# A change to a kernel

A Trainium2 kernel in Tile for eight cores. Each change is traced through the code before it is run; then its result is given, and at the end why.

## The inputs

From the reference program:

~~~python
kernel_name = 'mk_adj_preln_d1_adj_r2_12b02e'
~~~

The reference program's inputs, by name, type and shape, before any split over the cores:

~~~text
x: bfloat16 [8, 1024, 256]
adj: bfloat16 [8, 1024, 1024]
L0_gnn_W1: bfloat16 [512, 256]
L0_gnn_b1: bfloat16 [512]
L0_gnn_gamma: bfloat16 [512]
L0_gnn_beta: bfloat16 [512]
L0_gnn_W2: bfloat16 [256, 512]
L0_gnn_b2: bfloat16 [256]
~~~

## The kernel

This version passes the check below.

~~~python
from concourse import bass, mybir
import concourse.tile as tile
from concourse.masks import make_identity
from concourse.libnrt import get_dma_mask_from_physical, logical_to_physical_core_id, PhysicalAddress
F32 = mybir.dt.float32
BF16 = mybir.dt.bfloat16
I32 = mybir.dt.int32
ACT = mybir.ActivationFunctionType
OP = mybir.AluOpType
ENG = mybir.EngineType
MESH = ("core_a", "core_b", "hbm")
P = 128
KB = 8
D = 256
HID = 512
EPS = 1e-5
TINY = 1.1754944e-38
def input_shard_spec():
    return {"x": (MESH, None, None), "adj": (MESH, None, None)}
def kernel(tc, ins, outs):
    nc = tc.nc
    x, adj = ins["x"], ins["adj"]
    W1, b1 = ins["L0_gnn_W1"], ins["L0_gnn_b1"]
    gamma, beta = ins["L0_gnn_gamma"], ins["L0_gnn_beta"]
    W2, b2 = ins["L0_gnn_W2"], ins["L0_gnn_b2"]
    out = outs[0]
    out_v = out.rearrange("r (k p) d -> p r k d", p=P)
    pe, dve, act, pool = nc.tensor, nc.vector, nc.scalar, nc.gpsimd
    with (
        tc.sbuf_pool(name="sb", bufs=1) as sb,
        tc.sbuf_pool(name="wk", bufs=3) as wk,
        tc.psum_pool(name="ps", bufs=1) as ps,
    ):
        every = [sb.tile([P, 8, D], BF16, name=f"every{k}") for k in range(KB)]
        y = [sb.tile([P, D], BF16, name=f"y{k}") for k in range(KB)]
        x_sb = sb.tile([P, KB, D], BF16, name="x_sb")
        adj_sb = [sb.tile([P, KB, D], BF16, name=f"adj{q}") for q in range(4)]
        x_v = x[0].rearrange("(k p) d -> p k d", p=P)
        adj_v = adj[0].rearrange("(k p) e -> p k e", p=P)
        b1_sb = sb.tile([4, P], BF16, name="b1_sb")
        gamma_b = sb.tile([P, HID], BF16, name="gamma_b")
        w2_sb = sb.tile([P, 2, HID], BF16, name="w2_sb")
        wrow = sb.tile([P, 1024], BF16, name="wrow")
        beta_b = sb.tile([P, HID], BF16, name="beta_b")
        b2_b = sb.tile([P, D], BF16, name="b2_b")
        ident = sb.tile([P, P], BF16, name="ident")
        ones = sb.tile([P, 1], BF16, name="ones")
        epsc = sb.tile([P, 1], F32, name="epsc")
        junkw = sb.tile([P, 512], BF16, name="junkw")
        h_sb = sb.tile([P, KB, D + 8], BF16, name="h_sb")
        mv = sb.tile([P, KB, 2], F32, name="mv")
        rs = sb.tile([P, KB], F32, name="rs")
        nmr = sb.tile([P, KB], F32, name="nmr")
        H = sb.tile([P, KB, 1024], BF16, name="H")
        HT = sb.tile([P, KB, 1024], BF16, name="HT")
        deg = sb.tile([P, KB], F32, name="deg")
        Be = sb.tile([P, KB], F32, name="Be")
        m1 = sb.tile([P, KB, D], BF16, name="m1")
        Ds = sb.tile([P, KB], F32, name="Ds")
        Dr = sb.tile([P, KB], F32, name="Dr")
        Dn = sb.tile([P, KB], F32, name="Dn")
        Dnh = sb.tile([P, KB], BF16, name="Dnh")
        Dnb = sb.tile([P, 1024], F32, name="Dnb")
        vec = sb.tile([P, 4], F32, name="vec")
        w1t = sb.tile([P, 2, HID], BF16, name="w1t")
        w2g = sb.tile([P, 2, HID], BF16, name="w2g")
        w2n = sb.tile([P, 2, HID], BF16, name="w2n")
        wsum = sb.tile([P, 2], F32, name="wsum")
        wmean = sb.tile([P, 2], F32, name="wmean")
        w2c = sb.tile([P, 4, D], BF16, name="w2c")
        vcol = sb.tile([P, 2], F32, name="vcol")
        vch = sb.tile([P, 2], BF16, name="vch")
        v_b = sb.tile([P, D], F32, name="v_b")
        base = sb.tile([P, KB, D], F32, name="base")
        xb = sb.tile([P, KB, D], F32, name="xb")
        tT = sb.tile([P, 2, 1024], BF16, name="tT")
        rT = sb.tile([P, 4, 1024], BF16, name="rT")
        r2T = sb.tile([P, 4, 1024], BF16, name="r2T")
        xw2 = sb.tile([P, KB, D], BF16, name="xw2")
        mean = sb.tile([P, KB], F32, name="mean")
        var = sb.tile([P, KB], F32, name="var")
        rstd = sb.tile([P, KB], F32, name="rstd")
        m2 = sb.tile([P, KB, D], BF16, name="m2")
        Hb = lambda k, e: H[:, k, e * P : (e + 1) * P]
        b1c = lambda hb: vec[:, hb : hb + 1]
        def acc(shape, name, dt=F32):
            return ps.tile(shape, dt, name=name, tag="acc", bufs=6)
        def side(shape, name, dt=F32):
            return ps.tile(shape, dt, name=name, tag="side", bufs=2)
        def load(eng, t, src):
            eng.dma_start(out=t, in_=src)
        def bn(k):
            st = wk.tile([P, 6], F32, name="bst")
            dve.bn_stats(st[:], x_sb[:, k, :])
            return st
        def aggr(k, st):
            dve.bn_aggr(mv[:, k, :], st[:])
        def ln_root(g):
            ks = slice(g * 2, g * 2 + 2)
            act.activation(rs[:, ks], mv[:, ks, 1], ACT.Sqrt, bias=epsc[:])
        def ln_coef(g):
            ks = slice(g * 2, g * 2 + 2)
            dve.reciprocal(rs[:, ks], rs[:, ks])
            dve.scalar_tensor_tensor(nmr[:, ks], mv[:, ks, 0], -1.0, rs[:, ks], OP.mult, OP.mult)
        def norm_act(k):
            act.activation(h_sb[:, k, 0:D], x_sb[:, k, :], ACT.Relu, bias=nmr[:, k : k + 1], scale=rs[:, k : k + 1])
        def norm_dve(k):
            dve.tensor_scalar(h_sb[:, k, 0:D], x_sb[:, k, :], rs[:, k : k + 1], nmr[:, k : k + 1], OP.mult, OP.add)
            dve.tensor_scalar(h_sb[:, k, 0:D], h_sb[:, k, 0:D], 0.0, None, OP.max)
        def compare(q):
            dve.tensor_scalar(H[:, :, q * D : (q + 1) * D], adj_sb[q][:], 0.0, None, OP.not_equal)
        def transpose_load(g):
            c, e = g // 2 * 512, g % 2 * 4
            nc.sync.dma_start_transpose(out=HT[:, e : e + 4, c : c + 512], in_=adj[0, c : c + 512, e * P : (e + 4) * P])
        def transpose_compare(g):
            c, e = g // 2 * 512, g % 2 * 4
            dve.tensor_scalar(HT[:, e : e + 4, c : c + 512], HT[:, e : e + 4, c : c + 512], 0.0, None, OP.not_equal)
        sps = {}
        def s_mm(e, lo, hi):
            if lo == 0:
                sps[e] = acc([P, D + 1], "sp")
            for k in range(lo, hi):
                pe.matmul(sps[e][:], lhsT=Hb(k, e), rhs=h_sb[:, k, 0 : D + 1], start=k == 0, stop=k == KB - 1)
        def s_out(e):
            dve.tensor_scalar(deg[:, e : e + 1], sps[e][:, D : D + 1], 1.0, None, OP.max)
            dve.reciprocal(Be[:, e : e + 1], deg[:, e : e + 1])
            act.activation(m1[:, e, :], sps[e][:, 0:D], ACT.Copy, scale=Be[:, e : e + 1])
        def d_row(k):
            junk = wk.tile([P, 1024], BF16, name="djunk")
            dve.scalar_tensor_tensor(junk[:], H[:, k, :], 1.0, wrow[:], OP.mult, OP.mult, accum_out=Ds[:, k : k + 1])
        tps = {}
        def t_mm(ch, db, lo, hi):
            if lo == 0:
                tps[ch, db] = acc([P, 512], "tps")
            for e in range(lo, hi):
                pe.matmul(tps[ch, db][:], lhsT=m1[:, e, db * P : (db + 1) * P], rhs=HT[:, e, ch * 512 : (ch + 1) * 512], start=e == 0, stop=e == KB - 1)
        def t_out(ch, db):
            cs = slice(ch * 512, (ch + 1) * 512)
            dve.tensor_tensor(tT[:, db, cs], tps[ch, db][:], Dnb[:, cs], OP.mult)
        def dn_row(g):
            dps = side([P, 512], "dps")
            for j in range(4):
                k = g * 4 + j
                pe.matmul(dps[:, j * P : (j + 1) * P], lhsT=Dnh[:, k : k + 1].to_broadcast([P, P]), rhs=ident[:], start=j == 0, stop=j == 3)
            act.copy(Dnb[:, g * 512 : (g + 1) * 512], dps[:])
        def r_group(ch, hb):
            cs = slice(ch * 512, (ch + 1) * 512)
            rps = acc([P, 512], "rps")
            for db in range(2):
                pe.matmul(rps[:], lhsT=w1t[:, db, hb * P : (hb + 1) * P], rhs=tT[:, db, cs], start=db == 0, stop=db == 1)
            act.activation(rT[:, hb, cs], rps[:], ACT.Relu, bias=b1c(hb))
            dve.tensor_tensor(r2T[:, hb, cs], rT[:, hb, cs], rT[:, hb, cs], OP.mult)
        def stats(ch):
            ks = slice(ch * 4, ch * 4 + 4)
            stat = side([P, 2, 4], "stat")
            for q, src in ((0, rT), (1, r2T)):
                for j in range(4):
                    k = ch * 4 + j
                    for hb in range(4):
                        pe.matmul(stat[:, q, j : j + 1], lhsT=src[:, hb, k * P : (k + 1) * P], rhs=ones[:], start=q == 0 and j == 0 and hb == 0, stop=q == 1 and j == 3 and hb == 3)
            dve.tensor_scalar(mean[:, ks], stat[:, 0, :], 1.0 / HID, None, OP.mult)
            dve.tensor_tensor(var[:, ks], mean[:, ks], mean[:, ks], OP.mult)
            dve.scalar_tensor_tensor(var[:, ks], stat[:, 1, :], 1.0 / HID, var[:, ks], OP.mult, OP.subtract)
            dve.tensor_scalar(var[:, ks], var[:, ks], 0.0, None, OP.max)
            act.activation(rstd[:, ks], var[:, ks], ACT.Sqrt, bias=epsc[:])
            dve.reciprocal(rstd[:, ks], rstd[:, ks])
        def xw2_mm(k):
            xps = acc([P, D], "xps")
            for hb in range(4):
                pe.matmul(xps[:], lhsT=rT[:, hb, k * P : (k + 1) * P], rhs=w2c[:, hb, :], start=hb == 0, stop=hb == 3)
            return xps
        def xw2_out(k, xps):
            if k % 2 == 0:
                act.activation(xw2[:, k, :], xps[:], ACT.Copy, scale=rstd[:, k : k + 1])
            else:
                dve.tensor_scalar(xw2[:, k, :], xps[:], rstd[:, k : k + 1], None, OP.mult)
        mps = {}
        def m_mm(e, lo, hi):
            if lo == 0:
                mps[e] = (side if e == 1 else acc)([P, D], "mps")
            for k in range(lo, hi):
                pe.matmul(mps[e][:], lhsT=Hb(k, e), rhs=xw2[:, k, :], start=k == 0, stop=k == KB - 1)
        def m_out(e):
            dve.scalar_tensor_tensor(m2[:, e, :], mps[e][:], Be[:, e : e + 1], v_b[:], OP.mult, OP.add)
        with tc.manual_schedule(engines={ENG.SP, ENG.PE, ENG.DVE, ENG.Activation, ENG.Pool}):
            row = lambda v, n: v.rearrange("(o d) -> o d", o=1).to_broadcast([P, n])
            load(nc.sync, x_sb[:, 0:2, :], x_v[:, 0:2, :])
            load(nc.sync, x_sb[:, 2:4, :], x_v[:, 2:4, :])
            load(nc.sync, adj_sb[0][:], adj_v[:, :, 0:D])
            load(nc.sync, x_sb[:, 4:8, :], x_v[:, 4:8, :])
            load(nc.sync, adj_sb[1][:], adj_v[:, :, D : 2 * D])
            load(nc.sync, wrow[:], adj[0, 0:1, :].to_broadcast([P, 1024]))
            for q in range(2, 4):
                load(nc.sync, adj_sb[q][:], adj_v[:, :, q * D : (q + 1) * D])
            for g in range(4):
                transpose_load(g)
            load(nc.sync, w2_sb[:], W2.rearrange("(a p) d -> p a d", p=P))
            load(nc.sync, gamma_b[:], row(gamma, HID))
            load(nc.sync, b1_sb[:], b1.rearrange("(a p) -> a p", p=P))
            nc.sync.dma_start_transpose(out=w1t[:], in_=W1[:, :])
            load(nc.sync, beta_b[:], row(beta, HID))
            load(nc.sync, b2_b[:], row(b2, D))
            dve.memset(junkw[:], 0.0)
            dve.memset(epsc[:], EPS)
            act.activation(rstd[:, 0:1], epsc[:], ACT.Sqrt, bias=epsc[:])
            make_identity(nc, ident[:])
            pool.memset(h_sb[:, :, D : D + 1], 1.0)
            pool.memset(ones[:], 1.0)
            wps = acc([P, 512], "wps")
            for i in range(11):
                pe.matmul(wps[:], lhsT=junkw[:, 0:P], rhs=junkw[:], start=True, stop=True)
            st = {}
            st[0], st[1] = bn(0), bn(1)
            aggr(0, st[0])
            aggr(1, st[1])
            ln_root(0)
            st[2], st[3] = bn(2), bn(3)
            ln_coef(0)
            norm_act(0)
            aggr(2, st[2])
            aggr(3, st[3])
            ln_root(1)
            norm_act(1)
            compare(0)
            ln_coef(1)
            norm_act(2)
            norm_act(3)
            st[4], st[5] = bn(4), bn(5)
            aggr(4, st[4])
            aggr(5, st[5])
            ln_root(2)
            st[6], st[7] = bn(6), bn(7)
            ln_coef(2)
            norm_act(4)
            aggr(6, st[6])
            aggr(7, st[7])
            ln_root(3)
            norm_act(5)
            compare(1)
            ln_coef(3)
            norm_dve(6)
            norm_dve(7)
            for e in range(4):
                s_mm(e, 0, 4)
            for e in range(4):
                s_mm(e, 4, KB)
            compare(2)
            s_out(0)
            s_out(1)
            compare(3)
            s_out(2)
            s_out(3)
            for e in range(4, KB):
                s_mm(e, 0, KB)
                d_row(e - 4)
                s_out(e)
                if e == 4:
                    transpose_compare(0)
                if e == 6:
                    transpose_compare(1)
            dprod = []
            for k in range(5, KB):
                t = sb.tile([P, 1024], BF16, name=f"dprod{k}")
                pool.tensor_tensor(t[:], H[:, k, :], wrow[:], OP.mult)
                dprod.append(t)
            for k in range(4, 5):
                d_row(k)
            for k in range(5, KB):
                t = dprod[k - 5]
                act.activation(t[:], t[:], ACT.Copy, accum_out=Ds[:, k : k + 1])
            t_mm(0, 0, 0, 7)
            t_mm(0, 1, 0, 7)
            t_mm(0, 0, 7, 8)
            t_mm(0, 1, 7, 8)
            transpose_compare(2)
            transpose_compare(3)
            vps = acc([P, 4], "vps", BF16)
            pe.transpose(vps[:], b1_sb[:], ident[0:4, 0:4])
            act.copy(vec[:], vps[:])
            dve.tensor_scalar(Dr[:], Ds[:], TINY, None, OP.max)
            dve.reciprocal(Dr[:], Dr[:])
            dve.scalar_tensor_tensor(Dn[:], Ds[:], 0.0, Dr[:], OP.is_gt, OP.mult)
            dve.tensor_copy(Dnh[:], Dn[:])
            for a in range(2):
                dve.scalar_tensor_tensor(w2g[:, a, :], w2_sb[:, a, :], 1.0, gamma_b[:], OP.mult, OP.mult, accum_out=wsum[:, a : a + 1])
            dve.tensor_scalar(wmean[:], wsum[:], 1.0 / HID, None, OP.mult)
            for a in range(2):
                dve.tensor_scalar(w2n[:, a, :], w2g[:, a, :], wmean[:, a : a + 1], None, OP.subtract)
                nc.sync.dma_start_transpose(out=w2c[:, :, a * P : (a + 1) * P], in_=w2n[:, a, :])
            t_mm(1, 0, 0, KB)
            dn_row(0)
            dn_row(1)
            t_out(0, 0)
            t_out(0, 1)
            t_mm(1, 1, 0, KB)
            t_out(1, 0)
            t_out(1, 1)
            for a in range(2):
                t = sb.tile([P, HID], F32, name=f"vprod{a}")
                pool.tensor_tensor(t[:], w2_sb[:, a, :], beta_b[:], OP.mult)
                act.activation(t[:], t[:], ACT.Copy, accum_out=vcol[:, a : a + 1])
            act.copy(vch[:], vcol[:])
            pool.tensor_tensor(xb[:], x_sb[:], b2_b[:].unsqueeze(1).to_broadcast([P, KB, D]), OP.add)
            pool.tensor_tensor(base[:], xb[:], h_sb[:, :, 0:D], OP.add)
            for hb in range(4):
                r_group(0, hb)
            r_group(1, 0)
            r_group(1, 1)
            stats(0)
            r_group(1, 2)
            r_group(1, 3)
            for k in range(4):
                xw2_out(k, xw2_mm(k))
            stats(1)
            for k in range(4, 8):
                xw2_out(k, xw2_mm(k))
            m_mm(0, 0, 4)
            vps2 = side([P, D], "vps2")
            for a in range(2):
                pe.matmul(vps2[:, a * P : (a + 1) * P], lhsT=vch[:, a : a + 1].to_broadcast([P, P]), rhs=ident[:], start=a == 0, stop=a == 1)
            act.copy(v_b[:], vps2[:])
            m_mm(1, 0, 4)
            m_mm(2, 0, 4)
            for e in range(3):
                m_mm(e, 4, 8)
                m_out(e)
            for e in range(3, KB):
                m_mm(e, 0, KB)
                m_out(e)
            for k in range(KB):
                yps = acc([P, D], "yps")
                for e in range(KB):
                    pe.matmul(yps[:], lhsT=HT[:, e, k * P : (k + 1) * P], rhs=m2[:, e, :], start=e == 0, stop=e == KB - 1)
                dve.scalar_tensor_tensor(y[k][:], yps[:], Dn[:, k : k + 1], base[:, k, :], OP.mult, OP.add)
        with tc.collective(replica_groups=[list(range(8))], shared_outs=[t[:] for t in every], sems=KB) as cc:
            for arm in tc.SwitchCoreId([ENG.Pool, ENG.SP], n=256):
                rank = arm.logical % 8
                src = int(arm) % 128
                dst = logical_to_physical_core_id(arm.logical - rank, arm.node_id_4, trn_type="TRN2")
                if rank == 0:
                    cc.wait_entry_barrier(synchronizes=[t[:] for t in every])
                    inc = 0
                    for r in range(1, 8):
                        other = logical_to_physical_core_id(arm.logical + r, arm.node_id_4, trn_type="TRN2")
                        inc += get_dma_mask_from_physical(other, dst).bit_count()
                    for k in range(2):
                        nc.sync.dma_start(out=out_v[:, 0, k, :], in_=y[k][:])
                    for k in range(KB):
                        if k >= 2:
                            nc.sync.dma_start(out=out_v[:, 0, k, :], in_=y[k][:])
                        cc.wait_inc(cc.sems[k], inc, acquire=[every[k][:]])
                        nc.sync.dma_start(out=out_v[:, 1:8, k, :], in_=every[k][:, 1:8, :])
                else:
                    pa = PhysicalAddress.from_phys(dst, node_id=arm.node_id_4)
                    mask = get_dma_mask_from_physical(src, dst)
                    for k in range(KB):
                        cc.remote_dma(
                            every[k][:, rank, :], y[k][:], remote_sem=cc.sems[k],
                            pid=pa.pnc, routing_id=pa.rid, dma_engine_mask=mask,
                        )
~~~

## The check

Each version is built for the chip and then run in the instruction-level simulator with its race detector on. The run must end, and the outputs must be finite and agree with the reference within bounds. A version can fail by a data race, a semaphore race, a deadlock, NaN or inf, wrong values, a read of memory that it has not written, or a refusal by the build. The simulator fills memory that was never written with NaN and refuses most reads of bytes that still belong to an earlier tile. Tile gives a tile its slot at its first write; tiles of one tag take their slots in the order in which the code first writes them, while other ready work may be reordered; a deadlock over slots is found when the kernel is built.

## Change 1, to the kernel above

~~~diff
--- before.py
+++ after.py
@@ -45,7 +45,6 @@
         b2_b = sb.tile([P, D], BF16, name="b2_b")
         ident = sb.tile([P, P], BF16, name="ident")
         ones = sb.tile([P, 1], BF16, name="ones")
-        epsc = sb.tile([P, 1], F32, name="epsc")
         junkw = sb.tile([P, 512], BF16, name="junkw")
         h_sb = sb.tile([P, KB, D + 8], BF16, name="h_sb")
         mv = sb.tile([P, KB, 2], F32, name="mv")
@@ -61,12 +60,16 @@
         Dn = sb.tile([P, KB], F32, name="Dn")
         Dnh = sb.tile([P, KB], BF16, name="Dnh")
         Dnb = sb.tile([P, 1024], F32, name="Dnb")
+        Dc = sb.tile([P, 2, KB], F32, name="Dc")
+        rows = sb.tile([1, 3, HID], BF16, name="rows")
+        orow = sb.tile([1, P], BF16, name="orow")
+        dprod = sb.tile([P, KB, 1024], BF16, name="dprod")
+        nwmean = sb.tile([P, 2], F32, name="nwmean")
         vec = sb.tile([P, 4], F32, name="vec")
         w1t = sb.tile([P, 2, HID], BF16, name="w1t")
         w2g = sb.tile([P, 2, HID], BF16, name="w2g")
         w2n = sb.tile([P, 2, HID], BF16, name="w2n")
         wsum = sb.tile([P, 2], F32, name="wsum")
-        wmean = sb.tile([P, 2], F32, name="wmean")
         w2c = sb.tile([P, 4, D], BF16, name="w2c")
         vcol = sb.tile([P, 2], F32, name="vcol")
         vch = sb.tile([P, 2], BF16, name="vch")
@@ -95,13 +98,10 @@
             return st
         def aggr(k, st):
             dve.bn_aggr(mv[:, k, :], st[:])
-        def ln_root(g):
-            ks = slice(g * 2, g * 2 + 2)
-            act.activation(rs[:, ks], mv[:, ks, 1], ACT.Sqrt, bias=epsc[:])
-        def ln_coef(g):
-            ks = slice(g * 2, g * 2 + 2)
-            dve.reciprocal(rs[:, ks], rs[:, ks])
-            dve.scalar_tensor_tensor(nmr[:, ks], mv[:, ks, 0], -1.0, rs[:, ks], OP.mult, OP.mult)
+        def ln_rstd(lo, hi):
+            pool.tensor_scalar(rs[:, lo:hi], mv[:, lo:hi, 1], EPS, -0.5, OP.add, OP.pow)
+        def ln_bias(lo, hi):
+            pool.scalar_tensor_tensor(nmr[:, lo:hi], mv[:, lo:hi, 0], -1.0, rs[:, lo:hi], OP.mult, OP.mult)
         def norm_act(k):
             act.activation(h_sb[:, k, 0:D], x_sb[:, k, :], ACT.Relu, bias=nmr[:, k : k + 1], scale=rs[:, k : k + 1])
         def norm_dve(k):
@@ -126,8 +126,11 @@
             dve.reciprocal(Be[:, e : e + 1], deg[:, e : e + 1])
             act.activation(m1[:, e, :], sps[e][:, 0:D], ACT.Copy, scale=Be[:, e : e + 1])
         def d_row(k):
-            junk = wk.tile([P, 1024], BF16, name="djunk")
-            dve.scalar_tensor_tensor(junk[:], H[:, k, :], 1.0, wrow[:], OP.mult, OP.mult, accum_out=Ds[:, k : k + 1])
+            dve.scalar_tensor_tensor(dprod[:, k, :], H[:, k, :], 1.0, wrow[:], OP.mult, OP.mult, accum_out=Dc[:, 0, k : k + 1])
+        def d_prod(eng, k, lo=0, hi=1024):
+            eng.tensor_tensor(dprod[:, k, lo:hi], H[:, k, lo:hi], wrow[:, lo:hi], OP.mult)
+        def d_sum(k, lo=0, hi=1024):
+            act.activation(dprod[:, k, lo:hi], dprod[:, k, lo:hi], ACT.Copy, accum_out=Dc[:, lo // 512, k : k + 1])
         tps = {}
         def t_mm(ch, db, lo, hi):
             if lo == 0:
@@ -137,12 +140,12 @@
         def t_out(ch, db):
             cs = slice(ch * 512, (ch + 1) * 512)
             dve.tensor_tensor(tT[:, db, cs], tps[ch, db][:], Dnb[:, cs], OP.mult)
-        def dn_row(g):
+        def dn_row(ch):
             dps = side([P, 512], "dps")
             for j in range(4):
-                k = g * 4 + j
+                k = ch * 4 + j
                 pe.matmul(dps[:, j * P : (j + 1) * P], lhsT=Dnh[:, k : k + 1].to_broadcast([P, P]), rhs=ident[:], start=j == 0, stop=j == 3)
-            act.copy(Dnb[:, g * 512 : (g + 1) * 512], dps[:])
+            act.copy(Dnb[:, ch * 512 : (ch + 1) * 512], dps[:])
         def r_group(ch, hb):
             cs = slice(ch * 512, (ch + 1) * 512)
             rps = acc([P, 512], "rps")
@@ -161,9 +164,8 @@
             dve.tensor_scalar(mean[:, ks], stat[:, 0, :], 1.0 / HID, None, OP.mult)
             dve.tensor_tensor(var[:, ks], mean[:, ks], mean[:, ks], OP.mult)
             dve.scalar_tensor_tensor(var[:, ks], stat[:, 1, :], 1.0 / HID, var[:, ks], OP.mult, OP.subtract)
-            dve.tensor_scalar(var[:, ks], var[:, ks], 0.0, None, OP.max)
-            act.activation(rstd[:, ks], var[:, ks], ACT.Sqrt, bias=epsc[:])
-            dve.reciprocal(rstd[:, ks], rstd[:, ks])
+            dve.tensor_scalar(var[:, ks], var[:, ks], 0.0, EPS, OP.max, OP.add)
+            pool.tensor_scalar(rstd[:, ks], var[:, ks], -0.5, None, OP.pow)
         def xw2_mm(k):
             xps = acc([P, D], "xps")
             for hb in range(4):
@@ -183,123 +185,153 @@
         def m_out(e):
             dve.scalar_tensor_tensor(m2[:, e, :], mps[e][:], Be[:, e : e + 1], v_b[:], OP.mult, OP.add)
         with tc.manual_schedule(engines={ENG.SP, ENG.PE, ENG.DVE, ENG.Activation, ENG.Pool}):
-            row = lambda v, n: v.rearrange("(o d) -> o d", o=1).to_broadcast([P, n])
+            row = lambda v: v.rearrange("(o d) -> o d", o=1)
             load(nc.sync, x_sb[:, 0:2, :], x_v[:, 0:2, :])
             load(nc.sync, x_sb[:, 2:4, :], x_v[:, 2:4, :])
             load(nc.sync, adj_sb[0][:], adj_v[:, :, 0:D])
             load(nc.sync, x_sb[:, 4:8, :], x_v[:, 4:8, :])
-            load(nc.sync, adj_sb[1][:], adj_v[:, :, D : 2 * D])
-            load(nc.sync, wrow[:], adj[0, 0:1, :].to_broadcast([P, 1024]))
-            for q in range(2, 4):
+            for q in range(1, 4):
                 load(nc.sync, adj_sb[q][:], adj_v[:, :, q * D : (q + 1) * D])
-            for g in range(4):
-                transpose_load(g)
+            transpose_load(0)
+            transpose_load(1)
             load(nc.sync, w2_sb[:], W2.rearrange("(a p) d -> p a d", p=P))
-            load(nc.sync, gamma_b[:], row(gamma, HID))
-            load(nc.sync, b1_sb[:], b1.rearrange("(a p) -> a p", p=P))
+            transpose_load(2)
+            transpose_load(3)
             nc.sync.dma_start_transpose(out=w1t[:], in_=W1[:, :])
-            load(nc.sync, beta_b[:], row(beta, HID))
-            load(nc.sync, b2_b[:], row(b2, D))
+            load(nc.sync, beta_b[:], row(beta).to_broadcast([P, HID]))
+            load(nc.sync, b2_b[:], row(b2).to_broadcast([P, D]))
+            load(nc.scalar, rows[:, 0:2, :].rearrange("o a d -> o (a d)"), adj[0, 0:1, :])
+            load(nc.scalar, rows[:, 2, :], row(gamma))
+            load(nc.scalar, b1_sb[:], b1.rearrange("(a p) -> a p", p=P))
             dve.memset(junkw[:], 0.0)
-            dve.memset(epsc[:], EPS)
-            act.activation(rstd[:, 0:1], epsc[:], ACT.Sqrt, bias=epsc[:])
+            dve.memset(orow[:], 1.0)
             make_identity(nc, ident[:])
             pool.memset(h_sb[:, :, D : D + 1], 1.0)
             pool.memset(ones[:], 1.0)
-            wps = acc([P, 512], "wps")
-            for i in range(11):
-                pe.matmul(wps[:], lhsT=junkw[:, 0:P], rhs=junkw[:], start=True, stop=True)
+            pool.memset(Dc[:], 0.0)
+            def warm(n):
+                wps = side([P, 512], "wps")
+                for i in range(n):
+                    pe.matmul(wps[:], lhsT=junkw[:, 0:P], rhs=junkw[:], start=True, stop=True)
+            warm(6)
+            for i, (src, dst, cp) in enumerate((
+                (rows[:, 0, :], wrow[:, 0:512], act.copy),
+                (rows[:, 1, :], wrow[:, 512:1024], act.copy),
+            )):
+                bps = side([P, 512], "bps")
+                n = dst.shape[1]
+                pe.matmul(bps[:, 0:n], lhsT=orow[:], rhs=src, start=True, stop=True)
+                cp(dst, bps[:, 0:n])
+            gps = acc([P, 512], "gps")
+            pe.matmul(gps[:], lhsT=orow[:], rhs=rows[:, 2, :], start=True, stop=True)
+            vps = side([P, 4], "vps", BF16)
+            pe.transpose(vps[:], b1_sb[:], ident[0:4, 0:4])
+            dve.tensor_copy(vec[:], vps[:])
+            warm(4)
             st = {}
             st[0], st[1] = bn(0), bn(1)
             aggr(0, st[0])
             aggr(1, st[1])
-            ln_root(0)
+            ln_rstd(0, 2)
+            ln_bias(0, 2)
+            norm_act(0)
+            norm_act(1)
             st[2], st[3] = bn(2), bn(3)
-            ln_coef(0)
-            norm_act(0)
             aggr(2, st[2])
             aggr(3, st[3])
-            ln_root(1)
-            norm_act(1)
             compare(0)
-            ln_coef(1)
+            ln_rstd(2, 4)
+            st[4] = bn(4)
+            ln_bias(2, 4)
             norm_act(2)
             norm_act(3)
-            st[4], st[5] = bn(4), bn(5)
+            st[5] = bn(5)
             aggr(4, st[4])
             aggr(5, st[5])
-            ln_root(2)
-            st[6], st[7] = bn(6), bn(7)
-            ln_coef(2)
+            st[6] = bn(6)
+            ln_rstd(4, 6)
+            st[7] = bn(7)
+            ln_bias(4, 6)
             norm_act(4)
+            norm_act(5)
             aggr(6, st[6])
             aggr(7, st[7])
-            ln_root(3)
-            norm_act(5)
             compare(1)
-            ln_coef(3)
-            norm_dve(6)
+            ln_rstd(6, 8)
+            ln_bias(6, 8)
+            norm_act(6)
             norm_dve(7)
-            for e in range(4):
-                s_mm(e, 0, 4)
+            act.copy(gamma_b[:], gps[:])
+            for k in range(4):
+                s_mm(0, k, k + 1)
+                s_mm(1, k, k + 1)
+            s_mm(2, 0, 4)
+            s_mm(3, 0, 4)
             for e in range(4):
                 s_mm(e, 4, KB)
+            for k in range(5, KB):
+                d_prod(pool, k, 0, 512)
             compare(2)
             s_out(0)
             s_out(1)
             compare(3)
             s_out(2)
             s_out(3)
+            for k in range(5, KB):
+                d_prod(pool, k, 512, 1024)
+            d_prod(pool, 4)
             for e in range(4, KB):
                 s_mm(e, 0, KB)
-                d_row(e - 4)
-                s_out(e)
-                if e == 4:
-                    transpose_compare(0)
-                if e == 6:
-                    transpose_compare(1)
-            dprod = []
+            d_prod(dve, 2)
+            transpose_compare(0)
+            s_out(4)
+            d_sum(2)
+            d_prod(dve, 3)
+            s_out(5)
+            d_sum(3)
             for k in range(5, KB):
-                t = sb.tile([P, 1024], BF16, name=f"dprod{k}")
-                pool.tensor_tensor(t[:], H[:, k, :], wrow[:], OP.mult)
-                dprod.append(t)
-            for k in range(4, 5):
-                d_row(k)
+                d_sum(k, 0, 512)
+            s_out(6)
+            s_out(7)
+            transpose_compare(1)
+            d_row(0)
+            d_row(1)
             for k in range(5, KB):
-                t = dprod[k - 5]
-                act.activation(t[:], t[:], ACT.Copy, accum_out=Ds[:, k : k + 1])
-            t_mm(0, 0, 0, 7)
-            t_mm(0, 1, 0, 7)
-            t_mm(0, 0, 7, 8)
-            t_mm(0, 1, 7, 8)
+                d_sum(k, 512, 1024)
+            d_sum(4)
             transpose_compare(2)
-            transpose_compare(3)
-            vps = acc([P, 4], "vps", BF16)
-            pe.transpose(vps[:], b1_sb[:], ident[0:4, 0:4])
-            act.copy(vec[:], vps[:])
+            dve.tensor_tensor(Ds[:], Dc[:, 0, :], Dc[:, 1, :], OP.add)
             dve.tensor_scalar(Dr[:], Ds[:], TINY, None, OP.max)
             dve.reciprocal(Dr[:], Dr[:])
             dve.scalar_tensor_tensor(Dn[:], Ds[:], 0.0, Dr[:], OP.is_gt, OP.mult)
             dve.tensor_copy(Dnh[:], Dn[:])
-            for a in range(2):
-                dve.scalar_tensor_tensor(w2g[:, a, :], w2_sb[:, a, :], 1.0, gamma_b[:], OP.mult, OP.mult, accum_out=wsum[:, a : a + 1])
-            dve.tensor_scalar(wmean[:], wsum[:], 1.0 / HID, None, OP.mult)
-            for a in range(2):
-                dve.tensor_scalar(w2n[:, a, :], w2g[:, a, :], wmean[:, a : a + 1], None, OP.subtract)
-                nc.sync.dma_start_transpose(out=w2c[:, :, a * P : (a + 1) * P], in_=w2n[:, a, :])
-            t_mm(1, 0, 0, KB)
+            transpose_compare(3)
+            t_mm(0, 0, 0, 4)
+            t_mm(0, 1, 0, 4)
+            t_mm(0, 0, 4, 8)
+            t_mm(0, 1, 4, 8)
+            t_mm(1, 0, 0, 4)
+            t_mm(1, 1, 0, 4)
             dn_row(0)
-            dn_row(1)
             t_out(0, 0)
             t_out(0, 1)
-            t_mm(1, 1, 0, KB)
+            dn_row(1)
+            t_mm(1, 0, 4, 8)
+            t_mm(1, 1, 4, 8)
             t_out(1, 0)
             t_out(1, 1)
             for a in range(2):
+                pool.tensor_tensor(w2g[:, a, :], w2_sb[:, a, :], gamma_b[:], OP.mult)
+                act.activation(w2n[:, a, :], w2g[:, a, :], ACT.Copy, accum_out=wsum[:, a : a + 1])
+            act.mul(nwmean[:], wsum[:], -1.0 / HID)
+            for a in range(2):
+                act.activation(w2n[:, a, :], w2g[:, a, :], ACT.Identity, bias=nwmean[:, a : a + 1])
+                nc.sync.dma_start_transpose(out=w2c[:, :, a * P : (a + 1) * P], in_=w2n[:, a, :])
+            vprod = []
+            for a in range(2):
                 t = sb.tile([P, HID], F32, name=f"vprod{a}")
                 pool.tensor_tensor(t[:], w2_sb[:, a, :], beta_b[:], OP.mult)
-                act.activation(t[:], t[:], ACT.Copy, accum_out=vcol[:, a : a + 1])
-            act.copy(vch[:], vcol[:])
+                vprod.append(t)
             pool.tensor_tensor(xb[:], x_sb[:], b2_b[:].unsqueeze(1).to_broadcast([P, KB, D]), OP.add)
             pool.tensor_tensor(base[:], xb[:], h_sb[:, :, 0:D], OP.add)
             for hb in range(4):
@@ -309,6 +341,9 @@
             stats(0)
             r_group(1, 2)
             r_group(1, 3)
+            for a in range(2):
+                act.activation(vprod[a][:], vprod[a][:], ACT.Copy, accum_out=vcol[:, a : a + 1])
+            act.copy(vch[:], vcol[:])
             for k in range(4):
                 xw2_out(k, xw2_mm(k))
             stats(1)
~~~

### Trace

1. Hunks in order.
- Tiles `epsc` and `wmean` go. `Dc` [P,2,8] F32, `rows` [1,3,512] BF16, `orow` [1,128] BF16, `dprod` [P,8,1024] BF16 and `nwmean` [P,2] F32 come.
- `ln_root`/`ln_coef` become `ln_rstd`/`ln_bias` on Pool with `OP.pow`.
- `d_row` writes `dprod[:, k, :]` and `Dc[:, 0, k]`; `d_prod` and `d_sum` are new; the `djunk` tag goes.
- `dn_row` is renamed inside only. `stats` takes rstd by a Pool `pow`.
- Loads: `wrow` and `gamma_b` no longer come by DMA; `rows` and `b1_sb` load on the Activation queue; transposes and `w2_sb` are reordered.
- Start-up: `warm`, two `bps`, `gps`, and `vps` moved from tag `acc` to `side`.
- Layer norm order, `s_mm` order, D sums, `t_mm` split, w2 centring on Activation, `vcol` sums moved later.

2. Do any uses of removed names remain? `epsc` was read in `ln_root`, in `stats` and by the priming activation; all three are deleted. `wmean` was read in the w2 block, now `nwmean`. The list `dprod = []` is deleted, so the name stays the tile that `d_row`, `d_prod` and `d_sum` close over. The loop rebinds `src`, `dst`, `n` and `i`; `stats` has its own `src`, and the collective assigns `src` and `dst` again. `row(v)` now takes one argument, and its three callers pass one. No stale name.

3. Shapes of the new loads. `rows[:, 0:2, :].rearrange("o a d -> o (a d)")` is [1,1024], contiguous, against `adj[0, 0:1, :]`, [1,1024]. `rows[:, 2, :]` is [1,512] against `row(gamma)`, [1,512]. The destinations are BF16, as the old `wrow` and `gamma_b` loads from the same sources were, so there is no cast on a hardware queue. The Activation queue carries only plain loads; every `dma_start_transpose` stays on `nc.sync`, so no second transposing stream appears.

4. Is `wrow` written before it is read? Trip 0: `pe.matmul(bps[:, 0:n], lhsT=orow[:], rhs=rows[:, 0, :])` has K=1, M=128, N=512: one bank. `orow` is set by `dve.memset(orow[:], 1.0)`. The product is an fp32 copy of a bf16 value, and `act.copy` writes `wrow[:, 0:512]`. Trip 1 writes 512:1024. Both are traced before the first `d_prod`. `gps` is copied by `act.copy(gamma_b[:], gps[:])` before Pool's `w2g` product. Values stay exact in bf16.

5. `vps`: `pe.transpose(vps[:], b1_sb[:], ident[0:4, 0:4])` is a bf16 transpose into a bf16 tile, 4 elements per row, an even aligned count. `make_identity` precedes it. `dve.tensor_copy` reads PSUM into `vec` F32. Legal, and closed by the earlier `b1_sb` load.

6. Can the `side` slots deadlock? First writes run wps, bps0, bps1, vps, wps', dps0, dps1, stat0, stat1, vps2, mps1, over two slots. bps1 needs wps, which has only PE users. vps needs bps0, read by the first `act.copy`. wps' needs bps1, read by the second copy. dps0 needs vps, read by `dve.tensor_copy`. dps1 needs wps'. stat0 needs dps0, read by `act.copy(Dnb...)`. Every release precedes its claimant in the code, and each engine follows that order, so no cycle forms.

7. The `acc` tag, six slots: gps, sp0..sp3, sp4 fill them. sp5 needs gps, released by the `gamma_b` copy placed before the first `s_mm`. sp6 needs sp0 and sp7 needs sp1; `s_out(0)` and `s_out(1)` stand before `for e in range(4, KB)`. This matters because `s_out(4)` now follows all four `s_mm` calls: sp4..sp7 are open together, four of six. tps(0,0), (0,1), (1,0), (1,1) take the slots of sp2, sp3, sp4, sp5, each with its `s_out` earlier. The first rps takes sp6's, the third tps(0,0)'s after `t_out(0, 0)`. No cycle.

8. Accumulation: `s_mm(0, k, k + 1)` and `s_mm(1, k, k + 1)` alternate. `lo == 0` holds only at k=0, creating two tiles; `start` is true only at k=0. The Trainium skill warns that `first_mm` clears a whole bank's bits; the two tiles occupy different banks. The four `tps` groups are likewise separate banks. Sums stand.

9. D sums per k. k=0,1: `d_row`, into `Dc[:, 0, k]`. k=2,3: DVE product, `d_sum` whole row. k=4: Pool product, whole row. k=5..7: `d_sum(k, 0, 512)` writes `Dc[:, 0, k]`, and lo=512 gives `lo // 512` = 1. `Dc[:, 1, 0:5]` keeps zero from `pool.memset(Dc[:], 0.0)`. So `Ds` has every column, and every `Dc` byte is written. The half products at 0:512 read H after `compare(0)` and `compare(1)`; those at 512:1024 come after `compare(3)`. In-place reads by Activation are ordered behind Pool by tracked dependencies.

10. Layer norm. g=0: `ln_rstd(0, 2)` follows `aggr(0)` and `aggr(1)`; (var + 1e-5)^-0.5 equals the old reciprocal root. `ln_bias` gives -mean·rs. Calls (2,4), (4,6), (6,8) all follow their `aggr` pairs and precede their `norm`. `norm_act(6)` and `norm_dve(7)` cover the last two. `bst` with 3 slots: st3 reuses st0's after `aggr(0)`; st6 reuses st3's after `aggr(3)`. Closed.

11. Are Pool's operands legal? `mv`, `rs`, `nmr`, `var` and `rstd` are SBUF, so the rule that GpSimd cannot touch PSUM is kept. Whether Pool takes `scalar_tensor_tensor` and `OP.pow` is not stated by the Trainium skill; this stays an open risk. In `stats`, `max(var, 0) + EPS` keeps the base positive, so no NaN.

12. w2: `wsum` sums the bf16 `w2g`; `act.mul(nwmean, wsum, -1/512)`; `ACT.Identity` with bias subtracts the mean. The second write to `w2n` follows the first on Activation and is read by the transpose afterwards. `w2g` rounding before the sum shifts values only within bf16. `vprod` is summed before `vps2` reads `vch`.

13. `t_mm` reads `HT` after all four `transpose_compare` calls. K ranges 0..4 and 4..8 cover each group once, `stop` at e=7. `t_out(0, 0)` follows `dn_row(0)`, and `t_out(1, 0)` follows `dn_row(1)`.

14. Space: new dprod 16384 + rows 3072 + orow 256 + small, less djunk 6144 and three old products 6144: about +7.5 KB. The total is near 190 KB of 208 KiB. It fits with room.

15. No fault was met. The riskiest new access is the Activation read of `dprod` and the sum over `Dc`, closed by `pool.memset(Dc[:], 0.0)` and the complete k coverage. The remaining doubt is Pool's `pow` and `scalar_tensor_tensor`, which would be a build refusal. The forecast is a pass.

Verdict before the run: it passes the check (chance of passing: 84 in 100).

### Result

The version was refused by the build.

~~~text
AssertionError: tensor_scalar on nc.gpsimd: op0=add and op1=pow must each be one of bypass, add, subtract, mult, max, min, is_equal, is_gt, is_ge, is_le, is_lt, the Pool engine's TENSOR_SCALAR op set (neuron-cc: NCC_IXCG966 "Instruction engine check failed (Pool)"; a bit-vector op pair is a Vector-engine-only form there, NCC_IBIR766). not_equal and the bit-vector ops run on nc.vector.tensor_scalar; divide, pow, mod and abs_max on neither engine's tensor_scalar
~~~

## Trying a fix

The message quotes op0=add and op1=pow, which are the operators of `pool.tensor_scalar(rs[:, lo:hi], mv[:, lo:hi, 1], EPS, -0.5, OP.add, OP.pow)` in `ln_rstd`. The add is in Pool's listed set; the pow is not, and the message rules it out on Vector's `tensor_scalar` too. Step 11 left this as a doubt, not a finding. The first call, `ln_rstd(0, 2)`, meets it while the kernel is being built. The new line in `stats`, with `-0.5, None, OP.pow`, has the same slip. Both need another inverse root, and moving the pow to Vector cannot supply it. The Activation `Sqrt` with bias `epsc`, followed by Vector's `reciprocal`, passed before the change.

~~~diff
--- before.py
+++ after.py
@@ -46,4 +46,5 @@
         ident = sb.tile([P, P], BF16, name="ident")
         ones = sb.tile([P, 1], BF16, name="ones")
+        epsc = sb.tile([P, 1], F32, name="epsc")
         junkw = sb.tile([P, 512], BF16, name="junkw")
         h_sb = sb.tile([P, KB, D + 8], BF16, name="h_sb")
@@ -100,7 +101,9 @@
             dve.bn_aggr(mv[:, k, :], st[:])
         def ln_rstd(lo, hi):
-            pool.tensor_scalar(rs[:, lo:hi], mv[:, lo:hi, 1], EPS, -0.5, OP.add, OP.pow)
+            act.activation(rs[:, lo:hi], mv[:, lo:hi, 1], ACT.Sqrt, bias=epsc[:])
+            dve.reciprocal(rs[:, lo:hi], rs[:, lo:hi])
         def ln_bias(lo, hi):
-            pool.scalar_tensor_tensor(nmr[:, lo:hi], mv[:, lo:hi, 0], -1.0, rs[:, lo:hi], OP.mult, OP.mult)
+            pool.tensor_tensor(nmr[:, lo:hi], mv[:, lo:hi, 0], rs[:, lo:hi], OP.mult)
+            pool.tensor_scalar(nmr[:, lo:hi], nmr[:, lo:hi], -1.0, None, OP.mult)
         def norm_act(k):
             act.activation(h_sb[:, k, 0:D], x_sb[:, k, :], ACT.Relu, bias=nmr[:, k : k + 1], scale=rs[:, k : k + 1])
@@ -165,6 +168,7 @@
             dve.tensor_tensor(var[:, ks], mean[:, ks], mean[:, ks], OP.mult)
             dve.scalar_tensor_tensor(var[:, ks], stat[:, 1, :], 1.0 / HID, var[:, ks], OP.mult, OP.subtract)
-            dve.tensor_scalar(var[:, ks], var[:, ks], 0.0, EPS, OP.max, OP.add)
-            pool.tensor_scalar(rstd[:, ks], var[:, ks], -0.5, None, OP.pow)
+            dve.tensor_scalar(var[:, ks], var[:, ks], 0.0, None, OP.max)
+            act.activation(rstd[:, ks], var[:, ks], ACT.Sqrt, bias=epsc[:])
+            dve.reciprocal(rstd[:, ks], rstd[:, ks])
         def xw2_mm(k):
             xps = acc([P, D], "xps")
@@ -206,4 +210,5 @@
             dve.memset(junkw[:], 0.0)
             dve.memset(orow[:], 1.0)
+            dve.memset(epsc[:], EPS)
             make_identity(nc, ident[:])
             pool.memset(h_sb[:, :, D : D + 1], 1.0)
~~~

No pow remains. `epsc` is set before its first reader and adds 4 bytes of data per partition to about 190 KB. Sqrt, reciprocal, bias and normalisation stand in program order, so no wait cycle arises. `ln_bias` stays on Pool, split into a listed mult and a product form already used there, because its `scalar_tensor_tensor` might be refused next. The remaining risk is a second fault hidden in the new loads, broadcasts or D sums. Chance of passing: 85 in 100.

The patched version passed the check.

The run confirms that the kernel builds and passes with both `OP.pow` lines gone; the patched version was not run on a chip. The patch cures the fault. It gives up one part of the change: both inverse roots go back from Pool to Activation and Vector, while `ln_bias` stays on Pool. No run tested the split of its `scalar_tensor_tensor` alone, so the need for it is not proven.

## Why change 1 failed

The build's own op check decides the case: an operator must be in the op set of the engine and instruction that carry it, whatever its arithmetic would give. Before the change no line used a power. `ACT.Sqrt` with bias `epsc` and then `dve.reciprocal` formed every inverse root that the kernel used, and Pool ran no `tensor_scalar` of the kernel's own.

On a chip. The build refuses this version, so no program exists and nothing reaches a chip.

The trace in hindsight. Step 11 left the deciding question open: it called Pool's `OP.pow` an open risk, and step 15 still forecast a pass, though no line had closed the question. The kernel before the change showed a warning: its Pool compute was only `tensor_tensor` with mult and add, besides memsets and `make_identity`. Both `pow` lines were thus new op and engine pairings with no precedent. Step 10 checked the arithmetic of the `ln_rstd` line and step 11 the sign of the base in `stats`; both were sound, and neither settled whether the lines were legal. Step 15 then named the read of `dprod` and the sum over `Dc` as the riskiest access, while the fault lay in the doubt that it set aside. The pass of the patched version bears out that those sums were sound.

Step 14's "near 190 KB" was given without a sum.

To carry over. When a change moves arithmetic onto Pool, check each op of every `tensor_scalar` against Pool's op set: `pow` is refused there, and by the message on the Vector engine's `tensor_scalar` too, while an inverse root by `ACT.Sqrt` and `dve.reciprocal` passes.
